# A change to a kernel

A Trainium2 kernel in raw Bass. Each change is traced through the code before it is run; then its result is given, and at the end why.

## The inputs

From the reference program:

~~~python
kernel_name = 'mk_vit_tower_postln_d1_tok_img768_r4_0dd60a'
~~~

The reference program's inputs, by name, type and shape:

~~~text
x: float32 [64, 224, 224, 3]
L0_tok_W: float32 [768, 192]
L0_tok_b: float32 [192]
L0_tok_class_token: float32 [192]
L0_tok_pos_emb: float32 [197, 192]
L0_attn_w_attn: float32 [192, 576]
L0_attn_b_attn: float32 [576]
L0_attn_w_proj: float32 [192, 192]
L0_attn_b_proj: float32 [192]
L0_ffn_Wg: float32 [192, 8]
L0_ffn_W1: float32 [8, 192, 1024]
L0_ffn_W2: float32 [8, 512, 192]
~~~

## The kernel

This version passes the check below. Parts that the changes do not touch are left out, as marked.

~~~python
from contextlib import ExitStack
import concourse.bass as bass
from concourse import mybir
F32 = mybir.dt.float32
F32R = mybir.dt.float32r
F16 = mybir.dt.float16
BF16 = mybir.dt.bfloat16
I32 = mybir.dt.int32
U32 = mybir.dt.uint32
ALU = mybir.AluOpType
ACT = mybir.ActivationFunctionType
AX = mybir.AxisListType
P = 128
B, T, C = 64, 197, 192
N = B * T
NH, HD = 12, 16
KT = 768 // P
C2 = C - P
NPAIR = B // 2
TI = T + 1
TP = 2 * TI
# ... lines 22 to 24 left out
E, K2 = 8, 2
# ... lines 26 to 28 left out
SEG = -(-CAP // TILE3) * TILE3
NSLOT = E * K2 * SEG
ROW = C + 2
FAR = 1.0e6
EPS = 1e-5
SCALE = HD ** -0.5
VW = HD + 1
# ... lines 36 to 52 stand in the diff
def uses(bank, stages, before=None):
    names = [n for _, _, n, _ in PIECES]
    upto = names.index(before) if before else len(names)
    return sum(1 for _, st, _, b in PIECES[:upto] if b == bank and st in stages)
# ... lines 57 to 64 left out
        for par in range(2):
# ... lines 66 to 68 left out
def wait(eng, sem, value):
    if not (isinstance(value, int) and value <= 0):
        eng.wait_ge(sem, value)
class Words:
    def __init__(self, eng, words):
        self.eng, self.words, self.n = eng, words, 0
    def wait(self, *waits):
        for sem, value in waits:
            wait(self.eng, sem, value)
        self.n += 1
        w = self.words
        self.eng.tensor_tensor(w[:, self.n:self.n + 1], w[:, 0:1], w[:, 0:1], ALU.add)
def is_step(n):
    return not isinstance(n, int) or 0 <= n < NSTEP
class Banks:
    def __init__(self, i, stages, full, drained):
        self.i, self.stages, self.full, self.drained = i, stages, full, drained
# ... lines 86 to 91 left out
    def wait_free(self, eng, name):
        wait(eng, self.drained[self.bank[name]], self.count(name))
    def wait_full(self, eng, name):
        wait(eng, self.full[self.bank[name]], self.count(name) + 1)
    def is_drained(self, name):
        return self.drained[self.bank[name]], self.count(name) + 1
    def wait_drained(self, eng, name):
        wait(eng, *self.is_drained(name))
class Chain:
    def __init__(self, eng, sem, base):
        self.eng, self.sem, self.base, self.n = eng, sem, base, 0
# ... lines 103 to 105 left out
    def sync(self):
        wait(self.eng, *self.last())
    def last(self):
        return self.sem, self.base + self.n
def repeat(ap, n):
    s = list(ap.shape)
    return ap.unsqueeze(1).broadcast_to([s[0], n] + s[1:])
def attention_block(nc, d):
    with ExitStack() as ctx:
        def sb(name, shape, dt):
# ... lines 116 to 130 stand in the diff
        ident = sb("ident", [P, P], F32)
        masks = sb("masks", [P, 4, P], BF16)
        identb, maskb, onesb, lowb = (masks[:, n, :] for n in range(4))
        iota8, kbase = sb("iota8", [P, E], F32), sb("kbase", [P, 4, K2], F32)
# ... lines 135 to 152 stand in the diff
        p32 = [sb(f"p32_{n}", [P, 2, TI + T1], F32) for n in range(2)]
        p_hi = [sb(f"p_hi{n}", [P, 2, TI + T1], F16) for n in range(2)]
        p_lo = [sb(f"p_lo{n}", [P, 2, TI + T1], F16) for n in range(2)]
        ys = sb("ys", [P, 2, NH, VW], F32)
        rden = sb("rden", [P, 2, NH], F32)
        y32 = [sb(f"y32_{n}", [P, 4, C], F32) for n in range(2)]
        y0_hi, y0_lo, y1 = (sb(n, [P, TP], F32R) for n in ("y0_hi", "y0_lo", "y1"))
# ... lines 160 to 164 left out
        logit, top = sb("logit", [P, 4, E], F32), sb("top", [P, 4, E], F32)
# ... lines 166 to 170 left out
        pos, po = sb("pos", [P, 4, K2 * E], F32), sb("po", [P, 4, K2 * E], F32)
        carry = sb("carry", [P, K2 * E], F32)
        dif, ex, den = (sb(n, [P, 4], F32) for n in ("dif", "ex", "den"))
        G = [ctx.enter_context(nc.psum_tensor(f"G{n}", [P, 512], F32)) for n in range(2)]
        PV = ctx.enter_context(nc.psum_tensor("PV", [P, 512], F32))
        MT = ctx.enter_context(nc.psum_tensor("MT", [P, 512], F32))
        S = ctx.enter_context(nc.psum_tensor("S", [P, 2, 512], F32))
        ST = ctx.enter_context(nc.psum_tensor("ST", [P, 2, 512], F32))
        s_w, s_const = sem("weights_loaded"), sem("constants_ready")
        s_whi, s_set = sem("weights_hi"), sem("buffers_set")
        s_blank, s_clear = sem("blank_ready"), sem("dram_cleared")
        full = [sem("general0_full"), sem("general1_full")]
# ... lines 183 to 190 stand in the diff
        s_mt, s_mrow = sem("max_turned"), sem("max_row_ready")
        s_st, s_exp = sem("turned_scores_full"), sem("exp_ready")
        s_mask, s_phi, s_plo = sem("p_masked"), sem("p_hi_ready"), sem("p_lo_ready")
# ... lines 194 to 225 stand in the diff
                    for n, (im, hf, _, _) in enumerate(TILES):
                        sp.dma_start(d["x1"][bass.ds(p * (2 * T) + (im * T + hf * P), REAL[n]), :],
                                     pay[par][0:REAL[n], n, 2:2 + C]).then_inc(s_st1[par], 16)
            run_bodies(sp, body)
            for par in range(2):
# ... lines 231 to 237 stand in the diff
                pool.memset(t[:], value).then_inc(s_set, 1)
            pool.wait_ge(s_set, SETS)
            words = Words(pool, word_p)
            for n in range(2):
# ... lines 242 to 249 stand in the diff
                        b = s % 2
                        words.wait((s_exp, n + 1))
                        pool.affine_select(out=p32[b][:, :, 0:P], in_=p32[b][:, :, 0:P],
                                           compare_op=ALU.is_ge, fill=0.0, base=0,
# ... lines 254 to 260 left out
                    if s < 8 and 4 in stages:
                        p, o = i - 3, 1 - par
                        t, k = s // 2, s % 2
                        if s == 0:
                            words.wait((s_clear, 16 * NCLEAR), (s_slot, p + 1))
                        first = 2 if k == 0 else 0
                        pool.indirect_dma_start(
                            d["lists"][:, :],
                            bass.IndirectOffsetOnAxis(ap=slot[o][0:REAL[t], t, k:k + 1], axis=0),
                            pay[o][0:REAL[t], t, first:first + ROW], None,
                            bounds_check=NSLOT - 1, oob_is_err=False).then_inc(s_sc[o], 16)
# ... lines 272 to 283 stand in the diff
                    pool.tensor_tensor(r3, v3, part[0], ALU.subtract).then_inc(s_vstep, 1)
                    pool.wait_ge(s_vhi, i * 2 + 2)
                    pool.tensor_tensor(part[2], r3, part[1], ALU.subtract).then_inc(s_vsplit, 1)
            run_bodies(pool, body)
            for par in range(2):
                pool.wait_ge(s_sc[par], NPAIR // 2 * 8 * 16)
        @block.scalar
        def _(act):
            act.wait_ge(s_blank, 2)
            act.wait_ge(s_set, SETS)
            for e in range(E):
                for k in range(K2):
                    at = (e * K2 + k) * SEG
                    dst = d["lists"][at:at + SEG, :].rearrange("(p a t) c -> p a (t c)", p=P, t=TRIES)
# ... lines 298 to 316 stand in the diff
            def hi_pair(g, name, dst, sem_):
                g.wait_full(act, name)
                act.activation(dst, G[g.bank[name]][:, 0:TP], ACT.Copy).then_inc(sem_, 1)
            def body(i, turn, par, stages):
                g = body_at(i)
                for s in range(STEPS):
# ... lines 323 to 327 left out
                    if (2 in stages or s < 2) and is_step(n - 2):
                        b = s % 2
                        act.wait_ge(s_st, n - 1)
                        wait(act, s_plo, n - 3)
# ... lines 332 to 346 stand in the diff
                            hi_pair(g, name, y1[:], s_hi3)
                        elif name[:2] == "QK":
                            t = int(name[2:])
                            g.wait_full(act, name)
                            act.activation(qk_hi[t][:], src[:, 0:TP], ACT.Identity,
                                           bias=bqk[:, t:t + 1]).then_inc(s_hi1, 1)
                        elif name[:2] == "SL" and int(name[2:]) % 2 == 0:
                            g.wait_full(act, name)
                            q = int(name[2:])
                            dst = qs if q % 4 < 2 else ks
                            act.activation(dst[par][:, 2 * (q // 4) + q % 2, :], src[:, 0:TP], ACT.Copy)\
                                .then_inc(drained[g.bank[name]], 1)
                        elif name == "TR0":
                            g.wait_full(act, name)
                            act.activation(xt0[:], src[:, 0:TP], ACT.Copy)\
                                .then_inc(drained[g.bank[name]], 1)
                        elif name == "TR1":
                            g.wait_full(act, name)
                            act.activation(xt1[:], src[0:C2, 0:TP], ACT.Copy)\
                                .then_inc(drained[g.bank[name]], 1)
# ... lines 367 to 369 left out
                    if s == 3 and 3 in stages:
                        act.wait_ge(s_y, (i - 1) * 2)
                        twice(y_twice, y32[par]).then_inc(s_ytwice, 1)
                    if (2 in stages or s < 2) and is_step(n - 2):
# ... lines 374 to 383 stand in the diff
            run_bodies(act, body)
# ... lines 385 to 392 stand in the diff
                for t, (_, _, col, rows) in enumerate(TILES):
                    mm = pe.transpose(G[b][0:width, col:col + rows],
                                      src[0:rows, t, first:first + width], ident[0:rows, 0:rows])
                mm.then_inc(full[b], 1)
            def five(out, lhs, rhs):
                for n in range(5):
                    mm = pe.matmul(out, lhs[n], rhs[n], start=(n == 0), stop=(n == 4))
                return mm
            def body(i, turn, par, stages):
                g = body_at(i)
                pb = 1 - par
                for s in range(STEPS):
# ... lines 405 to 407 left out
                    if 2 in stages:
                        if s == 0:
                            body_at(i - 1).wait_drained(pe, "SL10")
                            body_at(i - 1).wait_drained(pe, "SL11")
                        wait(pe, s_m, n)
                        for hh in range(2):
# ... lines 414 to 419 left out
                            mm = pe.matmul(S[0:T1, hh, 2 * P:2 * P + T1], identb[0:T1, 0:T1],
                                           maskb[0:T1, 0:T1], start=False, stop=True)
                        mm.then_inc(s_s, 1)
                    if (2 in stages or s < 1) and is_step(n - 1):
                        q = (s - 1) % 2
                        pe.wait_ge(s_m, n)
                        wait(pe, s_mrow, n - 1)
# ... lines 427 to 429 left out
                    if (2 in stages or s < 2) and is_step(n - 2):
# ... lines 431 to 435 left out
                        wait(pe, s_exp, n - 2)
                        for hh in range(2):
# ... lines 438 to 441 left out
                            pe.matmul(ST[0:T1, hh, TI:TI + T1], ks[b2][hp, j2, cc + P:cc + TI],
                                      qs[b2][hp, j2, cc + P:cc + TI], start=True, stop=False)
                            mm = pe.matmul(ST[0:T1, hh, TI:TI + T1], row2[:, hh, 0:T1],
                                           row[:, P:TI], start=False, stop=True)
                        mm.then_inc(s_st, 1)
                    for name in g.pieces(s):
# ... lines 448 to 470 stand in the diff
                                turned(g, name, y32[par], 0)
                            else:
                                pe.wait_ge(s_ytwice, i - 1)
                                turned(g, name, y_twice, 0)
                        elif name[:2] == "TR":
                            if name == "TR0":
                                pe.wait_ge(s_x1, i - 1)
                                turned(g, name, pay[par], 2)
                            else:
                                turned(g, name, pay[par], 2 + P, C2 + 2)
# ... lines 481 to 488 stand in the diff
                                 [wa_hi[:, 0, w], wa_hi[:, 0, w], wa_lo[:, 0, w], wa_hi[:, 1, w],
                                  wa_lo[:, 1, w]],
                                 [h0_hi[:], h0_lo[:], h0_hi[:], h1[:], h1[:]]).then_inc(full[b], 1)
                        elif name[:2] == "SL":
# ... lines 493 to 496 left out
                            for part in range(2):
                                mm = pe.matmul(G[b][:, 0:TP], sel[:, 4 * which + 2 * jj + part, :],
                                               (qk_lo if part else qk_hi)[t][:],
                                               start=(part == 0), stop=(part == 1))
# ... lines 501 to 515 stand in the diff
                                g.wait_drained(pe, "TY1")
                            g.wait_free(pe, name)
                            for hf in range(2):
                                _, _, col, rows = TILES[2 * int(name[2]) + hf]
                                c = slice(col, col + rows)
                                mm = five(G[b][0:rows, hf * C:(hf + 1) * C],
# ... lines 522 to 524 left out
                            mm.then_inc(full[b], 1)
                        elif name == "LG":
                            g.wait_drained(pe, "TR0")
                            g.wait_drained(pe, "TR1")
                            g.wait_free(pe, name)
                            for t, (_, _, col, rows) in enumerate(TILES):
                                o = G[b][0:rows, t * E:(t + 1) * E]
                                pe.matmul(o, xt0[:, col:col + rows], wg0[:], start=True, stop=False)
                                mm = pe.matmul(o, xt1[:, col:col + rows], wg1[:], start=False, stop=True)
                            mm.then_inc(full[b], 1)
                        elif name == "RT":
# ... lines 536 to 542 left out
                            pe.matmul(G[b][:, w:w + K2 * E], onesb, acc[:, 4], start=True, stop=True)\
                                .then_inc(full[b], 1)
                    if (2 in stages or s < 3) and is_step(n - 3):
# ... lines 546 to 549 left out
                        wait(pe, s_pvt, n - 3)
                        if s3 == 0:
                            pe.wait_ge(s_vsplit, i - (0 if s >= 3 else 1))
                        for hh in range(2):
# ... lines 554 to 561 left out
                            pe.matmul(o1, p_lo[q][:, hh, P:TI], v0, start=False, stop=False)
                            pe.matmul(o1, p_hi[q][0:T1, hh, TI:TI + T1], v1, start=False, stop=False)
                            mm = pe.matmul(o1, p_lo[q][0:T1, hh, TI:TI + T1], v1, start=False, stop=True)
                        mm.then_inc(s_pv, 1)
# ... lines 566 to 580 stand in the diff
            D3 = 23
            def rest(src, hi, lo, rows):
                return dve.tensor_tensor(lo[rows], src[rows, 0:TP], hi[rows].bitcast(F32), ALU.subtract)
            def body(i, turn, par, stages):
# ... lines 585 to 589 left out
                for s in range(STEPS):
                    n = (i - 1) * STEPS + s
                    if 2 in stages:
                        dve.wait_ge(s_s, n + 1)
                        wait(dve, s_mt, n - 1)
                        q = s % 2
                        dve.tensor_reduce(rmax[q][:, 0, :], S[:, :, 0:P], AX.X, ALU.max, negate=True)
                        dve.tensor_reduce(rmax[q][0:T1, 1, :], S[0:T1, :, P:P + TI], AX.X, ALU.max,
                                          negate=True).then_inc(s_m, 1)
                    for name in g.pieces(s):
                        b = g.bank[name]
# ... lines 601 to 624 stand in the diff
                            dve.wait_ge(s_hi1, i * 5 + (t + 3))
                            dve.scalar_tensor_tensor(
                                out=qk_lo[t][:], in0=src[:, 0:TP], scalar=bqk[:, t:t + 1],
                                in1=qk_hi[t][:].bitcast(F32), op0=ALU.add, op1=ALU.subtract)\
                                .then_inc(drained[b], 1)
                        elif name[:2] == "SL" and int(name[2:]) % 2 == 1:
                            g.wait_full(dve, name)
                            q = int(name[2:])
                            dst = qs if q % 4 < 2 else ks
                            dve.tensor_copy(dst[par][:, 2 * (q // 4) + q % 2, :], src[:, 0:TP])\
# ... lines 635 to 657 stand in the diff
                                g.wait_drained(dve, "PR1")
                                for t in range(4):
                                    ins = dve.bn_stats(stats[:, t, :], r[:, t, :])
                                ch.mark(ins)
                                words.wait(ch.last())
# ... lines 663 to 668 left out
                        elif name == "LG":
                            g.wait_full(dve, name)
                            lv = src[:, 0:4 * E].rearrange("p (a b e) -> p a b e", b=2, e=E)
                            dst = logit[:].rearrange("p (a b) e -> p a b e", b=2)
                            dve.tensor_copy(dst[:, :, 0], lv[:, :, 0])
                            dve.tensor_copy(dst[0:T1, :, 1], lv[0:T1, :, 1]).then_inc(drained[b], 1)
                            words.wait(g.is_drained("LG"))
# ... lines 676 to 678 left out
                            words.wait(ch.last())
# ... lines 680 to 698 left out
                        elif name == "RT":
# ... lines 700 to 705 left out
                            dve.tensor_tensor(carry[:], src[:, w:w + K2 * E], carry[:], ALU.add)\
                                .then_inc(drained[b], 1)
# ... lines 708 to 725 left out
                            ch.mark(dve.tensor_scalar(pb[:, :, 1], tid[:], float(N), None, ALU.add))
                            ch.sync()
                            ch.mark(dve.tensor_scalar(tid[:], tid[:], float(2 * T), None, ALU.add))
# ... lines 729 to 734 stand in the diff
                            dve.wait_ge(s_sc[par], (turn - 1) * 8 * 16)
                        dve.wait_ge(s_rstd, p + 1)
                        for t in range(4):
# ... lines 738 to 745 left out
                    if (2 in stages or s < 3) and is_step(n - 3):
# ... lines 747 to 749 left out
                        if j3 == 0:
                            wait(dve, s_y, (i - 1 if s >= 3 else i - 2) * 2 + im3)
# ... lines 752 to 756 left out
                        if j3 == 5:
# ... lines 758 to 760 left out
                            dve.reciprocal(rden[:], ys[:, :, :, HD]).then_inc(s_d2, 1)
# ... lines 762 to 769 left out
def expert_block(nc, d):
# ... lines 771 to 773 left out
    with ExitStack() as ctx:
        def sb(name, shape, dt):
            return ctx.enter_context(nc.sbuf_tensor(name, shape, dt))
        def sem(name):
            return ctx.enter_context(nc.semaphore(name))
        ident = sb("e_ident", [P, P], F32)
        word_p = sb("e_word", [1, NWORDS], F32)
        raw = [sb(f"e_raw{n}", [P, WCOLS], F32) for n in range(2)]
# ... lines 782 to 784 left out
        rows = [sb(f"rows{n}", [P, 3, ROW], F32) for n in range(2)]
        twice = [sb(f"twice{n}", [P, 3, P], F32) for n in range(2)]
        wt = [sb(f"wt{n}", [P, 3], F32) for n in range(4)]
# ... lines 788 to 797 left out
        XT = [ctx.enter_context(nc.psum_tensor(f"XT{n}", [P, 512], F32)) for n in range(2)]
# ... lines 799 to 803 left out
        s_whi, s_wlo = sem("e_weights_hi"), sem("e_weights_split")
        s_rows = [sem("rows0_loaded"), sem("rows1_loaded")]
        s_twice = sem("columns_twice")
        s_xt, s_xhi, s_split = sem("rows_turned"), sem("rows_hi"), sem("rows_split")
# ... lines 808 to 819 left out
        def parts(j, e):
            cols, to = weight_piece(j)
            src = raw[e][:, cols]
# ... lines 823 to 827 left out
        def _(sp):
# ... lines 829 to 845 left out
        def _(pool):
# ... lines 847 to 850 left out
            for j in range(10):
                src, hi, _ = parts(j, 0)
# ... lines 853 to 868 left out
            with pool.Fori(0, E // 2) as it:
                columns_twice(it, 0)
                for cc in range(NC2):
# ... lines 872 to 877 left out
                    src, hi, _ = parts(j, e)
# ... lines 879 to 887 left out
        def _(pe):
            pe.wait_ge(s_id, 16)
            def turn_rows(it, cc):
                x0, _, _ = layout(cc)
# ... lines 892 to 1028 left out
def last_block(nc, d, out):
    TPP = 6
    NB = 4
    NCH = N // (P * TPP) // NB * NB
    REST = N - NCH * P * TPP
    RT = 5
    RP = REST // RT
    assert RP * RT == REST and RP <= P
    with ExitStack() as ctx:
        def sb(name, shape, dt):
            return ctx.enter_context(nc.sbuf_tensor(name, shape, dt))
        def sem(name):
            return ctx.enter_context(nc.semaphore(name))
        a, y0, y1, o = ([sb(f"t_{name}_{n}", [P, TPP, C], F32) for n in range(NB)]
# ... lines 1043 to 1047 left out
        half = sb("t_half", [P, TPP], F32)
# ... lines 1049 to 1069 left out
        def _(sp):
            def body(c, turn, q, rows, t):
                wait(sp, s_o, c - (NB - 1))
                for dst, v, ap, f in ((a, x_v, d["x1"], 0), (y0, y0_v, d["y"], 0), (y1, y1_v, d["y"], N)):
                    src = v[c] if rows == P else rest(ap, f)
# ... lines 1075 to 1077 left out
        def _(pool):
# ... lines 1079 to 1095 left out
        def _(dve):
# ... lines 1097 to 1123 left out
        def _(act):
            def body(c, turn, q, rows, t):
                wait(act, s_st[q], turn * 16)
                act.wait_ge(s_shift, c + 1)
                for n in range(t):
                    ins = act.activation(o[q][0:rows, n, :], a[q][0:rows, n, :], ACT.Identity,
                                         bias=shift[q][0:rows, n:n + 1], scale=rstd[q][0:rows, n:n + 1])
                ins.then_inc(s_o, 1)
                act.wait_ge(s_o, c + 1)
                dst = out_v[c] if rows == P else rest(out, 0)
                act.dma_start(dst, o[q][0:rows, 0:t, :]).then_inc(s_st[q], 16)
# ... lines 1135 to 1137 left out
def build(nc, d, out):
    d = dict(d)
    d["x1"] = nc.dram_tensor("x1_tokens", [N, C], F32).ap()
    d["lists"] = nc.dram_tensor("expert_lists", [NSLOT, ROW], F32).ap()
# ... lines 1142 to 1145 left out
def kernel(x, L0_tok_W, L0_tok_b, L0_tok_class_token, L0_tok_pos_emb, L0_attn_w_attn,
           L0_attn_b_attn, L0_attn_w_proj, L0_attn_b_proj, L0_ffn_Wg, L0_ffn_W1, L0_ffn_W2):
    import ml_dtypes
    import numpy as np
    import concourse.bacc as bacc
    from concourse.bass_utils import run_bass_kernel_spmd
    f32, bf16 = np.float32, ml_dtypes.bfloat16
# ... lines 1153 to 1179 stand in the diff
    wexp = np.stack([np.concatenate([
        feature_tiles(w1[e % E]).reshape(P, -1),
        w2[e % E].reshape(HM, P, C).transpose(1, 0, 2).reshape(P, -1)], axis=1) for e in range(E + 2)])
    ins["wexp"] = wexp
    sel = np.zeros((P, 2, 2, 2, P), bf16)
    for jj in range(2):
        for hh in range(2):
            for r in range(4):
                for e in range(HD):
                    src, dst = HD * (2 * jj + hh) + e, 64 * hh + HD * r + e
# ... lines 1190 to 1205 left out
    for name, value in ins.items():
# ... lines 1207 to 1213 left out
~~~

## The check

Each version is built for the chip and then run in the instruction-level simulator with its race detector on. The run must end, and the outputs must be finite and agree with the reference within bounds. A version can fail by a data race, a semaphore race, a deadlock, NaN or inf, wrong values, a read of memory that it has not written, or a refusal by the build. The simulator fills memory that was never written with NaN and refuses most reads of bytes that still belong to an earlier tile. The race detector takes semaphore waits and drains, with what follows from them, as order. Queue order serves between TensorE's matmuls and transposes, except in the row-tile case below; on another engine it does not order a compute instruction's write after an earlier compute instruction's read, whatever the distance. It also counts as data races, when nothing orders them, two engines on one PSUM bank and 32-partition quadrant, reads included; two matmuls from different row tiles of one tiling mode into one bank and quadrant; and two Pool instructions in which different Q7 cores both read or both write the same 16 partitions, the cores being counted from each operand's start partition. A wait on an engine's compute instruction covers its earlier compute instructions. Most reads of SBUF or PSUM bytes last written under another tensor's name are refused, padding included.

## Change 1, to the kernel above

~~~diff
--- before.py
+++ after.py
@@ -36,17 +36,17 @@
 HM = HID // P
 WCOLS = 2 * 2 * HID + HM * C
 NWORDS = 256
-TRIES = 5
+TRIES = 3
 TILES = [(im, hf, im * TI + hf * P, T1 if hf else P) for im in range(2) for hf in range(2)]
 REAL = [T - P if hf else P for _, hf, _, _ in TILES]
 PIECES = [
-    (0, 1, "E0", 0), (1, 1, "E1", 1), (2, 1, "TX0", 0), (2, 1, "TX1", 1),
+    (0, 1, "E0", 0), (1, 1, "E1", 1),
     (3, 1, "QK0", 0), (3, 1, "QK1", 1), (4, 3, "TY0", 0), (4, 3, "TY1", 1),
     (4, 1, "QK2", 0), (5, 3, "PR0", 1), (5, 1, "SL0", 0), (5, 1, "SL1", 1), (6, 3, "PR1", 0),
-    (6, 1, "SL2", 1), (6, 1, "SL3", 0), (7, 1, "SL4", 1), (7, 1, "SL5", 0),
-    (8, 3, "TR0", 1), (8, 3, "TR1", 0), (8, 1, "SL6", 1), (8, 1, "SL7", 0),
-    (9, 3, "LG", 1), (9, 1, "SL8", 0), (9, 1, "SL9", 1), (10, 1, "SL10", 0), (10, 1, "SL11", 1),
-    (11, 3, "RT", 0), (11, 1, "V0", 1), (11, 1, "V1", 0),
+    (6, 1, "SL2", 1), (6, 1, "SL3", 0), (7, 1, "SL4", 1), (7, 1, "SL5", 0), (7, 1, "V0", 1),
+    (8, 3, "TR0", 0), (8, 3, "TR1", 1), (8, 1, "SL6", 0), (8, 1, "SL7", 1),
+    (9, 3, "LG", 0), (9, 1, "SL8", 1), (9, 1, "V1", 0), (10, 1, "SL9", 1), (10, 1, "SL10", 0),
+    (10, 1, "V2", 1), (11, 3, "RT", 0), (11, 1, "SL11", 1), (11, 1, "V3", 0),
 ]
 def stages_of(i):
     return tuple(k for k in (1, 2, 3, 4) if 0 <= i - (k - 1) < NPAIR)
@@ -116,15 +116,14 @@
             return ctx.enter_context(nc.sbuf_tensor(name, shape, dt))
         def sem(name):
             return ctx.enter_context(nc.semaphore(name))
-        raw = sb("raw", [P, 2 * 3 * C + 2 * C], F32)
-        wtok = sb("wtok", [P, KT, C], F32)
-        wa_hi, wa_lo = sb("wa_hi", [P, 2, 3 * C], F32R), sb("wa_lo", [P, 2, 3 * C], F32R)
+        wtok_hi, wtok_lo = (sb(n, [P, KT, 2 * P], F32R) for n in ("wtok_hi", "wtok_lo"))
+        wa_hi, wa_lo = sb("wa_hi", [P, 2, 4 * C], F32R), sb("wa_lo", [P, 2, 4 * C], F32R)
         wp_hi, wp_lo = sb("wp_hi", [P, 2, C], F32R), sb("wp_lo", [P, 2, C], F32R)
         wg0, wg1 = sb("wg0", [P, E], F32), sb("wg1", [C2, E], F32)
         bqk = sb("bqk", [P, 3], F32)
-        bv, bp = sb("bv", [P, C], F32), sb("bp", [P, C], F32)
-        postab, biastab = sb("postab", [P, 2, C], F32), sb("biastab", [P, 2, C], F32)
-        addend = sb("addend", [P, 2, C], F32)
+        bvp = sb("bvp", [P, 2 * C], F32)
+        postab, biastab = sb("postab", [P, 2, TI], F32), sb("biastab", [P, 2, TI], F32)
+        addend = sb("addend", [P, 2, TI], F32)
         selb = sb("selb", [P, 8 * P], BF16)
         sel = sb("sel", [P, 8, P], F32R)
         row2b, row2 = sb("row2b", [2, 2 * P], BF16), sb("row2", [2, 2, P], F32R)
@@ -135,18 +134,21 @@
         valid, tid = sb("valid", [P, 4], F32), sb("tid", [P, 4], F32)
         half = sb("half", [P, 4], F32)
         blank = sb("blank", [P, K2, TRIES, ROW], F32)
-        zeros = sb("zeros", [P, 7 * C], F32)
+        zeros = sb("zeros", [P, C], F32)
         word_v, word_p = sb("word_v", [1, NWORDS], F32), sb("word_p", [1, NWORDS], F32)
         x = [sb(f"x{n}", [P, KT, TP], F32) for n in range(2)]
-        h = sb("h", [P, 4, C], F32)
-        hb = [sb(f"hb{n}", [P, 4, C], F32) for n in range(2)]
+        x_hi, x_lo = (sb(n, [P, KT, TP], F32R) for n in ("x_hi", "x_lo"))
+        ht = [sb(f"ht{n}", [P, TP], F32) for n in range(2)]
         h0_hi, h0_lo, h1 = (sb(n, [P, TP], F32R) for n in ("h0_hi", "h0_lo", "h1"))
         qk_hi = [sb(f"qk_hi{n}", [P, TP], F32R) for n in range(3)]
         qk_lo = [sb(f"qk_lo{n}", [P, TP], F32R) for n in range(3)]
         qs = [sb(f"qs{n}", [P, NH // 2, TP], F32R) for n in range(2)]
         ks = [sb(f"ks{n}", [P, NH // 2, TP], F32R) for n in range(2)]
-        v32, vrest = sb("v32", [P, 4, C], F32), sb("vrest", [P, 4, C], F32)
-        h_twice, y_twice = sb("h_twice", [P, 4, P], F32), sb("y_twice", [P, 4, P], F32)
+        vh = [sb(f"vh{n}", [P, 4, 2 * C], F32) for n in range(2)]
+        raw = x[1][:].rearrange("p a b -> p (a b)")[:, 0:2 * 5 * C]
+        wtok = vh[1][:].rearrange("p a b -> p (a b)").rearrange("p (a b) -> p a b", a=KT)
+        assert 4 * 2 * C == KT * 2 * P
+        vrest, y_twice = sb("vrest", [P, 4, C], F32), sb("y_twice", [P, 4, P], F32)
         vs = [sb(f"vs{n}", [P, 4, NH, 3, VW], BF16) for n in range(2)]
         rmax = [sb(f"rmax{n}", [P, 2, 2], F32) for n in range(2)]
         maxrow = [sb(f"maxrow{n}", [2, TI], F32R) for n in range(2)]
@@ -183,8 +185,9 @@
         drained = [sem("general0_drained"), sem("general1_drained")]
         s_x = [sem("x0_loaded"), sem("x1_loaded")]
         s_hi1, s_hi3 = sem("hi_part1"), sem("hi_part3")
-        s_htwice, s_ytwice = sem("h_columns_twice"), sem("y_columns_twice")
-        s_hb, s_vstep, s_vsplit = sem("h_plus_bias"), sem("v_rest"), sem("v_split")
+        s_ytwice = sem("y_columns_twice")
+        s_xhi, s_xlo, s_hlo = sem("x_hi_part"), sem("x_split"), sem("h_split")
+        s_vstep, s_vsplit = sem("v_rest"), sem("v_split")
         s_vhi = sem("v_rounded")
         s_d2, s_d3 = sem("vector_step2"), sem("vector_step3")
         s_s, s_m = sem("scores_full"), sem("max_ready")
@@ -194,32 +197,37 @@
         s_pv, s_pvt, s_y = sem("pv_full"), sem("pv_taken"), sem("y_ready")
         s_var, s_rstd = sem("variance_ready"), sem("rstd_ready")
         s_dif, s_ex = sem("gate_difference"), sem("gate_exp")
+        s_wsplit, s_vhset = sem("weights_split"), sem("vh1_set")
         s_x1, s_slot = sem("x1_ready"), sem("slots_ready")
         s_st1 = [sem("x1_stored0"), sem("x1_stored1")]
         s_sc = [sem("rows_scattered0"), sem("rows_scattered1")]
-        loads = [(wtok, "wtok"), (raw, "raw"), (wg0, "wg0"), (wg1, "wg1"), (bqk, "bqk"),
-                 (bv, "bv"), (bp, "bp"), (postab, "pos"), (biastab, "bias"), (selb, "sel"),
+        loads = [(wg0, "wg0"), (wg1, "wg1"), (bqk, "bqk"),
+                 (bvp, "bvp"), (postab, "pos"), (biastab, "bias"), (selb, "sel"),
                  (row2b, "row2"), (ident, "ident"), (masks, "masks"), (iota8, "iota8"),
                  (kbase, "kbase"), (valid, "valid"), (tid, "tid")]
-        SETS = 18
-        NCLEAR = E * K2 + 5
-        READY = 6
+        SETS = 17
+        NCLEAR = E * K2 + 1
+        READY = 5
+        XSTEPS = range(4, 4 + KT)
         def body_at(i):
             return Banks(i, stages_of(i) if isinstance(i, int) else (1, 2, 3, 4), full, drained)
         def v_parts(par):
-            part = [vs[par][:, :, :, c, 0:HD].rearrange("p t h e -> p (t h) e") for c in range(3)]
-            return (part, v32[:].rearrange("p t (h e) -> p (t h) e", e=HD),
-                    vrest[:].rearrange("p t (h e) -> p (t h) e", e=HD))
+            part = [vs[par][:, :, :, c, 0:HD] for c in range(3)]
+            return (part, vh[par][:, :, 0:C].rearrange("p t (h e) -> p t h e", e=HD),
+                    vrest[:].rearrange("p t (h e) -> p t h e", e=HD))
         block = ctx.enter_context(nc.Block())
         @block.sync
         def _(sp):
+            sp.dma_start(wtok, d["wtok"]).then_inc(s_w, 16)
+            sp.dma_start(raw, d["raw"]).then_inc(s_w, 16)
             for dst, name in loads:
                 sp.dma_start(dst[:], d[name]).then_inc(s_w, 16)
+            sp.dma_start(x[0][:], d["xt"][0]).then_inc(s_x[0], 16)
+            sp.wait_ge(s_wsplit, 1)
             def body(i, turn, par, stages):
                 if 1 in stages:
-                    if not isinstance(i, int) or i >= 2:
-                        body_at(i - 2).wait_full(sp, "E1")
-                    sp.dma_start(x[par][:], d["xt"][i]).then_inc(s_x[par], 16)
+                    wait(sp, s_xlo, i * KT)
+                    sp.dma_start(x[1 - par][:], d["xt"][i + 1]).then_inc(s_x[1 - par], 16)
                 if 3 in stages:
                     p = i - 2
                     sp.wait_ge(s_x1, p + 1)
@@ -231,7 +239,7 @@
                 sp.wait_ge(s_st1[par], NPAIR // 2 * 4 * 16)
         @block.gpsimd
         def _(pool):
-            for t, value in ((h, 0.0), (v32, 0.0), (logit, 0.0), (r, 0.0), (ys, 1.0), (half, -0.5),
+            for t, value in ((vh[0], 0.0), (logit, 0.0), (r, 0.0), (ys, 1.0), (half, -0.5),
                              (acc, 0.0), (carry, 0.0), (zeros, 0.0), (p32[0], 0.0), (p32[1], 0.0),
                              (pay[0], 0.0), (pay[1], 0.0), (vs[0], 0.0), (vs[1], 0.0), (blank, 0.0),
                              (word_v, 0.0), (word_p, 0.0)):
@@ -242,8 +250,15 @@
                 pool.memset(vs[n][:, :, :, 0, HD:VW], 1.0).then_inc(s_const, 1)
                 c = ROW - 1 if n == 0 else 1
                 pool.memset(blank[:, n, :, c:c + 1], FAR).then_inc(s_blank, 1)
+            def x_rest(p, q, k):
+                pool.wait_ge(s_xhi, p * KT + (k + 1))
+                pool.tensor_tensor(x_lo[:, k], x[q][:, k], x_hi[:, k].bitcast(F32), ALU.subtract)\
+                    .then_inc(s_xlo, 1)
+            pool.wait_ge(s_wsplit, 1)
+            pool.memset(vh[1][:], 0.0).then_inc(s_vhset, 1)
+            for k in range(KT):
+                x_rest(0, 0, k)
             def body(i, turn, par, stages):
-                g = body_at(i)
                 for s in range(STEPS):
                     n = (i - 1) * STEPS + s - 2
                     if (2 in stages or s < 2) and is_step(n):
@@ -272,12 +287,12 @@
                     if s == 7 and 3 in stages:
                         pool.wait_ge(s_var, i - 1)
                         pool.tensor_tensor(rstd[:], rstd[:], half[:], ALU.pow).then_inc(s_rstd, 1)
-                    if s == 7 and 1 in stages:
-                        g.wait_drained(pool, "E1")
-                        if 3 in stages:
-                            g.wait_drained(pool, "PR1")
-                        pool.tensor_tensor(hb[par][:], h[:], repeat(bp[:], 4), ALU.add)\
-                            .then_inc(s_hb, 1)
+                    if s == 1 and 1 in stages:
+                        pool.wait_ge(s_hi1, i * 5 + 1)
+                        pool.tensor_tensor(h0_lo[:], ht[0][:], h0_hi[:].bitcast(F32), ALU.subtract)\
+                            .then_inc(s_hlo, 1)
+                    if s in XSTEPS and 1 in stages:
+                        x_rest(i + 1, 1 - par, s - XSTEPS[0])
                 if 1 in stages:
                     part, v3, r3 = v_parts(par)
                     pool.wait_ge(s_vhi, i * 2 + 1)
@@ -298,19 +313,23 @@
                     src = blank[:, k].rearrange("p t c -> p (t c)")
                     act.dma_start(dst, repeat(src, SEG // P // TRIES)).then_inc(s_clear, 16)
             yd = d["y"].rearrange("(p t) c -> p (t c)", p=P)
-            for q in range(4):
-                dst = yd[:, q * 49 * C:(q + 1) * 49 * C].rearrange("p (a c) -> p a c", c=7 * C)
-                act.dma_start(dst, repeat(zeros[:], 7)).then_inc(s_clear, 16)
-            act.dma_start(yd[:, 196 * C:197 * C], zeros[:, 0:C]).then_inc(s_clear, 16)
-            act.wait_ge(s_w, 16 * len(loads))
+            act.dma_start(yd.rearrange("p (a c) -> p a c", c=C), repeat(zeros[:], K2 * N // P))\
+                .then_inc(s_clear, 16)
+            act.wait_ge(s_w, 16 * (len(loads) + 2))
             act.activation(sel[:].rearrange("p a b -> p (a b)"), selb[:], ACT.Copy).then_inc(s_const, 1)
             act.activation(row2[:].rearrange("p a b -> p (a b)"), row2b[:], ACT.Copy)\
                 .then_inc(s_const, 1)
-            a = 2 * 3 * C
+            a = 2 * 4 * C
             act.activation(wa_hi[:].rearrange("p a b -> p (a b)"), raw[:, 0:a], ACT.Copy)\
                 .then_inc(s_whi, 1)
             act.activation(wp_hi[:].rearrange("p a b -> p (a b)"), raw[:, a:], ACT.Copy)\
                 .then_inc(s_whi, 1)
+            act.activation(wtok_hi[:], wtok, ACT.Copy).then_inc(s_whi, 1)
+            def x_round(q, k):
+                act.activation(x_hi[:, k], x[q][:, k], ACT.Copy).then_inc(s_xhi, 1)
+            act.wait_ge(s_x[0], 16)
+            for k in range(KT):
+                x_round(0, k)
             def twice(dst, src):
                 return act.activation(dst[:].rearrange("p t (a b) -> p t a b", a=2),
                                       src[:, :, P:C].unsqueeze(2).broadcast_to([P, 4, 2, C2]), ACT.Copy)
@@ -332,15 +351,12 @@
                         act.activation(p32[b][:, :, 0:TI], ST[:, :, 0:TI], ACT.Exp, scale=SCALE)
                         act.activation(p32[b][0:T1, :, TI:TI + T1], ST[0:T1, :, TI:TI + T1],
                                        ACT.Exp, scale=SCALE).then_inc(s_exp, 1)
-                    if s == 2 and 1 in stages:
-                        g.wait_drained(act, "E1")
-                        twice(h_twice, h).then_inc(s_htwice, 1)
                     for name in g.pieces(s):
                         src = G[g.bank[name]]
-                        if name == "TX0":
-                            hi_pair(g, name, h0_hi[:], s_hi1)
-                        elif name == "TX1":
-                            hi_pair(g, name, h1[:], s_hi1)
+                        if name[0] == "E":
+                            g.wait_drained(act, name)
+                            k = int(name[1])
+                            act.activation((h0_hi, h1)[k][:], ht[k][:], ACT.Copy).then_inc(s_hi1, 1)
                         elif name == "TY0":
                             hi_pair(g, name, y0_hi[:], s_hi3)
                         elif name == "TY1":
@@ -374,10 +390,16 @@
                         act.wait_ge(s_mask, n * 2 - 2)
                         wait(act, s_pv, n - 3)
                         act.activation(p_hi[s % 2][:], p32[s % 2][:], ACT.Copy).then_inc(s_phi, 1)
+                    if s in XSTEPS and 1 in stages:
+                        k = s - XSTEPS[0]
+                        if k == 0:
+                            g.wait_full(act, "E1")
+                            act.wait_ge(s_x[1 - par], (turn + 1 + par) * 16)
+                        x_round(1 - par, k)
                 if 1 in stages:
                     part, v3, r3 = v_parts(par)
-                    g.wait_drained(act, "V0")
-                    g.wait_drained(act, "V1")
+                    g.wait_drained(act, "V2")
+                    g.wait_drained(act, "V3")
                     act.activation(part[0], v3, ACT.Copy).then_inc(s_vhi, 1)
                     act.wait_ge(s_vstep, i + 1)
                     act.activation(part[1], r3, ACT.Copy).then_inc(s_vhi, 1)
@@ -385,8 +407,9 @@
             act.wait_ge(s_clear, 16 * NCLEAR)
         @block.tensor
         def _(pe):
-            pe.wait_ge(s_w, 16 * len(loads))
+            pe.wait_ge(s_w, 16 * (len(loads) + 2))
             pe.wait_ge(s_const, READY)
+            pe.wait_ge(s_wsplit, 1)
             def turned(g, name, src, first, width=P):
                 g.wait_free(pe, name)
                 b = g.bank[name]
@@ -448,23 +471,16 @@
                         b = g.bank[name]
                         if name[0] == "E":
                             if name == "E0":
-                                pe.wait_ge(s_x[par], (turn + 1) * 16)
+                                pe.wait_ge(s_xlo, (i + 1) * KT)
                             g.wait_free(pe, name)
-                            for hf in range(2):
-                                _, _, col, rows = TILES[2 * int(name[1]) + hf]
-                                for k in range(KT):
-                                    mm = pe.matmul(G[b][0:rows, hf * C:(hf + 1) * C],
-                                                   x[par][:, k, col:col + rows], wtok[:, k, :],
-                                                   start=(k == 0), stop=(k == KT - 1))
+                            w = slice(int(name[1]) * P, (int(name[1]) + 1) * P)
+                            for k in range(KT):
+                                for c, (wt, xp) in enumerate(((wtok_hi, x_hi), (wtok_lo, x_hi),
+                                                              (wtok_hi, x_lo))):
+                                    mm = pe.matmul(G[b][:, 0:TP], wt[:, k, w], xp[:, k],
+                                                   start=(k == 0 and c == 0),
+                                                   stop=(k == KT - 1 and c == 2))
                             mm.then_inc(full[b], 1)
-                        elif name[:2] == "TX":
-                            if name == "TX0":
-                                g.wait_drained(pe, "E0")
-                                g.wait_drained(pe, "E1")
-                                turned(g, name, h, 0)
-                            else:
-                                pe.wait_ge(s_htwice, i + 1)
-                                turned(g, name, h_twice, 0)
                         elif name[:2] == "TY":
                             if name == "TY0":
                                 pe.wait_ge(s_y, (i - 1) * 2)
@@ -481,8 +497,7 @@
                         elif name[:2] == "QK":
                             t = int(name[2])
                             if t == 0:
-                                g.wait_drained(pe, "TX0")
-                                g.wait_drained(pe, "TX1")
+                                pe.wait_ge(s_hlo, (i + 1) * 2)
                             g.wait_free(pe, name)
                             w = slice(t * P, (t + 1) * P)
                             five(G[b][:, 0:TP],
@@ -501,15 +516,16 @@
                             mm.then_inc(full[b], 1)
                         elif name[0] == "V":
                             g.wait_free(pe, name)
-                            for hf in range(2):
-                                _, _, col, rows = TILES[2 * int(name[1]) + hf]
-                                c = slice(col, col + rows)
-                                w = slice(2 * C, 3 * C)
-                                mm = five(G[b][0:rows, hf * C:(hf + 1) * C],
-                                          [h0_hi[:, c], h0_lo[:, c], h0_hi[:, c], h1[:, c], h1[:, c]],
-                                          [wa_hi[:, 0, w], wa_hi[:, 0, w], wa_lo[:, 0, w],
-                                           wa_hi[:, 1, w], wa_lo[:, 1, w]])
-                            mm.then_inc(full[b], 1)
+                            _, _, col, rows = TILES[int(name[1])]
+                            c = slice(col, col + rows)
+                            w, v = slice(2 * C, 4 * C), slice(2 * C, 3 * C)
+                            out, outv = G[b][0:rows, 0:2 * C], G[b][0:rows, 0:C]
+                            pe.matmul(out, h0_hi[:, c], wa_hi[:, 0, w], start=True, stop=False)
+                            pe.matmul(outv, h0_hi[:, c], wa_lo[:, 0, v], start=False, stop=False)
+                            pe.matmul(out, h0_lo[:, c], wa_hi[:, 0, w], start=False, stop=False)
+                            pe.matmul(outv, h1[:, c], wa_lo[:, 1, v], start=False, stop=False)
+                            pe.matmul(out, h1[:, c], wa_hi[:, 1, w], start=False, stop=True)\
+                                .then_inc(full[b], 1)
                         elif name[:2] == "PR":
                             if name == "PR0":
                                 g.wait_drained(pe, "TY0")
@@ -566,15 +582,17 @@
             run_bodies(pe, body)
         @block.vector
         def _(dve):
-            dve.wait_ge(s_w, 16 * len(loads))
+            dve.wait_ge(s_w, 16 * (len(loads) + 2))
             dve.tensor_tensor(addend[:], postab[:], biastab[:], ALU.add).then_inc(s_const, 1)
-            dve.wait_ge(s_whi, 2)
-            a = 2 * 3 * C
+            dve.wait_ge(s_whi, 3)
+            dve.tensor_tensor(wtok_lo[:], wtok, wtok_hi[:].bitcast(F32), ALU.subtract)
+            a = 2 * 4 * C
             dve.tensor_tensor(wa_lo[:].rearrange("p a b -> p (a b)"), raw[:, 0:a],
                               wa_hi[:].rearrange("p a b -> p (a b)").bitcast(F32), ALU.subtract)
             dve.tensor_tensor(wp_lo[:].rearrange("p a b -> p (a b)"), raw[:, a:],
                               wp_hi[:].rearrange("p a b -> p (a b)").bitcast(F32), ALU.subtract)\
-                .then_inc(s_const, 1)
+                .then_inc(s_wsplit, 1)
+            dve.wait_ge(s_vhset, 1)
             dve.wait_ge(s_set, SETS)
             dve.wait_ge(s_const, READY)
             words = Words(dve, word_v)
@@ -601,24 +619,17 @@
                         src = G[b]
                         if name[0] == "E":
                             g.wait_full(dve, name)
-                            if name == "E0":
-                                wait(dve, s_hb, i)
-                            for hf in range(2):
-                                t = 2 * int(name[1]) + hf
-                                rows = TILES[t][3]
-                                ins = dve.scalar_tensor_tensor(
-                                    out=h[0:rows, t, :], in0=src[0:rows, hf * C:(hf + 1) * C],
-                                    scalar=1.0 / 255.0, in1=addend[0:rows, hf, :],
-                                    op0=ALU.mult, op1=ALU.add)
-                            ins.then_inc(drained[b], 1)
-                        elif name in ("TX0", "TX1", "TY0", "TY1"):
+                            k = int(name[1])
+                            wait(dve, s_hlo, i * 2)
+                            dve.scalar_tensor_tensor(
+                                out=ht[k][:].rearrange("p (a b) -> p a b", a=2),
+                                in0=src[:, 0:TP].rearrange("p (a b) -> p a b", a=2),
+                                scalar=1.0 / 255.0, in1=repeat(addend[:, k], 2),
+                                op0=ALU.mult, op1=ALU.add).then_inc(drained[b], 1)
+                        elif name[:2] == "TY":
                             k = int(name[2])
-                            if name[1] == "X":
-                                dve.wait_ge(s_hi1, i * 5 + (k + 1))
-                                hi, lo = (h0_hi, h0_lo) if k == 0 else (h1, h1)
-                            else:
-                                dve.wait_ge(s_hi3, p * 2 + (k + 1))
-                                hi, lo = (y0_hi, y0_lo) if k == 0 else (y1, y1)
+                            dve.wait_ge(s_hi3, p * 2 + (k + 1))
+                            hi, lo = (y0_hi, y0_lo) if k == 0 else (y1, y1)
                             rest(src, hi, lo, every if k == 0 else upper).then_inc(drained[b], 1)
                         elif name[:2] == "QK":
                             t = int(name[2])
@@ -635,23 +646,19 @@
                                 .then_inc(drained[b], 1)
                         elif name[0] == "V":
                             g.wait_full(dve, name)
-                            wait(dve, s_vsplit, i)
-                            for hf in range(2):
-                                t = 2 * int(name[1]) + hf
-                                rows = TILES[t][3]
-                                ins = dve.tensor_tensor(v32[0:rows, t, :],
-                                                        src[0:rows, hf * C:(hf + 1) * C],
-                                                        bv[0:rows, :], ALU.add)
-                            ins.then_inc(drained[b], 1)
+                            wait(dve, s_vsplit, i - 1)
+                            t = int(name[1])
+                            rows = TILES[t][3]
+                            dve.tensor_tensor(vh[par][0:rows, t, :], src[0:rows, 0:2 * C],
+                                              bvp[0:rows, :], ALU.add).then_inc(drained[b], 1)
                         elif name[:2] == "PR":
                             g.wait_full(dve, name)
-                            wait(dve, s_hb, i - 1)
                             for hf in range(2):
                                 t = 2 * int(name[2]) + hf
                                 rows = TILES[t][3]
                                 ins = dve.tensor_tensor(r[0:rows, t, :],
                                                         src[0:rows, hf * C:(hf + 1) * C],
-                                                        hb[par][0:rows, t, :], ALU.add)
+                                                        vh[par][0:rows, t, C:2 * C], ALU.add)
                             ins.then_inc(drained[b], 1)
                             if name == "PR1":
                                 g.wait_drained(dve, "PR0")
@@ -729,6 +736,10 @@
                             dve.tensor_tensor(pb[:, :, 0], ex[:], pb[:, :, C + 2], ALU.mult)\
                                 .then_inc(s_slot, 1)
                             assert ch.n == D3, ch.n
+                    if s == 2 and 1 in stages:
+                        dve.wait_ge(s_hi1, i * 5 + 2)
+                        dve.tensor_tensor(h1[C2:P], ht[1][C2:P], h1[C2:P].bitcast(F32), ALU.subtract)\
+                            .then_inc(s_hlo, 1)
                     if s == 7 and 3 in stages:
                         if not isinstance(i, int) or p >= 2:
                             dve.wait_ge(s_st1[par], (turn - 1) * 4 * 16)
@@ -1153,27 +1164,28 @@
     ins = {}
     px = np.asarray(x).reshape(B, 14, 16, 14, 16, 3).transpose(2, 4, 5, 0, 1, 3)
     px = px.reshape(KT, P, NPAIR, 2, T - 1)
-    xt = np.zeros((NPAIR, P, KT, 2, TI), f32)
-    xt[..., 1:T] = px.transpose(2, 1, 0, 3, 4)
-    ins["xt"] = xt.reshape(NPAIR, P, KT, TP)
-    ins["wtok"] = np.asarray(L0_tok_W).reshape(KT, P, C).transpose(1, 0, 2)
+    xt = np.zeros((NPAIR + 1, P, KT, 2, TI), f32)
+    xt[:NPAIR, ..., 1:T] = px.transpose(2, 1, 0, 3, 4)
+    ins["xt"] = xt.reshape(NPAIR + 1, P, KT, TP)
+    twice = np.concatenate([np.arange(C), np.arange(P, C)])
+    ins["wtok"] = np.asarray(L0_tok_W)[:, twice].reshape(KT, P, 2 * P).transpose(1, 0, 2)
     def feature_tiles(w):
         return np.stack([w[:P], np.concatenate([w[P:], w[P:]])], axis=1)
     heads = np.arange(C).reshape(3, 64)
     order = np.concatenate([np.concatenate([g, C + g]) for g in heads] + [2 * C + np.arange(C)])
     wa, ba = np.asarray(L0_attn_w_attn)[:, order], np.asarray(L0_attn_b_attn)[order]
     wp, bp = np.asarray(L0_attn_w_proj), np.asarray(L0_attn_b_proj)
+    wa = np.concatenate([wa, np.eye(C, dtype=f32)], axis=1)
     ins["raw"] = np.concatenate([feature_tiles(wa).reshape(P, -1), feature_tiles(wp).reshape(P, -1)], axis=1)
     ins["bqk"] = ba[:2 * C].reshape(3, P).T
-    ins["bv"] = np.broadcast_to(ba[2 * C:], (P, C))
-    ins["bp"] = np.broadcast_to(bp, (P, C))
-    def token_tiles(t):
-        full = np.zeros((2 * P, C), f32)
-        full[:T] = t
-        return full.reshape(2, P, C).transpose(1, 0, 2)
-    ins["pos"] = token_tiles(np.asarray(L0_tok_pos_emb))
-    ins["bias"] = token_tiles(np.concatenate([np.asarray(L0_tok_class_token)[None],
-                                              np.broadcast_to(np.asarray(L0_tok_b), (T - 1, C))]))
+    ins["bvp"] = np.broadcast_to(np.concatenate([ba[2 * C:], bp]), (P, 2 * C))
+    def image_columns(t):
+        full = np.zeros((C, TI), f32)
+        full[:, :T] = t.T
+        return feature_tiles(full)
+    ins["pos"] = image_columns(np.asarray(L0_tok_pos_emb))
+    ins["bias"] = image_columns(np.concatenate([np.asarray(L0_tok_class_token)[None],
+                                                np.broadcast_to(np.asarray(L0_tok_b), (T - 1, C))]))
     wg = np.asarray(L0_ffn_Wg)
     ins["wg0"], ins["wg1"] = wg[:P], wg[P:]
     w1, w2 = np.asarray(L0_ffn_W1), np.asarray(L0_ffn_W2)
~~~

### Trace

1. Hunks in order.
   - TRIES goes from 5 to 3. TX pieces go, V splits into four, and some banks swap.
   - Buffers: `raw` and `wtok` become views of `x[1]` and `vh[1]`. New: `wtok_hi/lo`, `x_hi/lo`, `ht`, `vh`. `wa_*` widens to 4C. `h`, `hb`, `v32`, `h_twice` go.
   - Semaphores: `s_xhi`, `s_xlo`, `s_hlo`, `s_wsplit`, `s_vhset` come. `s_htwice`, `s_hb` go.
   - Counts: SETS 17, NCLEAR 17, READY 5. `v_parts` has four dims.
   - SP loads pair i+1. Pool gains `x_rest`, `h0_lo` and the `vh[1]` memset. ACT gains `x_round` and rounds `ht`.
   - PE: three-term E, V with identity columns. DVE: E into `ht`, V into `vh`, PR from `vh`, low half of `h1`.
   - Host: transposed tables, doubled columns, an extra `xt` pair.

2. Counts. The memset list holds vh0, logit, r, ys, half, acc, carry, zeros, two p32, two pay, two vs, blank and two words: 17. `s_const` gets 2 from Pool, 2 from ACT and 1 from DVE: 5. Clears are 16 + 1. `s_w` waits add 2 for the two separate loads. `s_hi1` gets E0, E1, QK0-2: 5 per body, matching `i * 5 + (t + 3)`. All agree.

3. Clearing. `yd` has 2·12608/128 = 197 groups of C, and `repeat(zeros[:], 197)` matches. That is 25216 runs, about 1576 per engine, far under 65,535. TRIES must divide SEG//P; the lines fixing CAP and TILE3 are left out. The expert rows are `[P, 3, ROW]`, which suggests a tile of 3 × 128, and then 3 divides. Not decided by printed lines, but nothing points against it.

4. The views. `raw` needs 1920 words of 2376 in `x[1]`; `wtok` needs 1536 of 1536 in `vh[1]`. Does anything overwrite them early? ACT reads both and raises `s_whi` to 3. DVE waits for 3, does the three subtractions, and the last increments `s_wsplit`. SP waits on that before loading `x[1]`, and Pool before the `vh[1]` memset. DVE waits `s_vhset` before its pieces. The tensor names remain `x1` and `vh1`, so no foreign-name read. Closed.

5. x buffers. Body 0 loads `x[1]` with pair 1, and ACT waits `s_x[1]` ≥ (0+1+0)·16 = 16. Body 1 loads `x[0]` with pair 2, ACT waits (0+1+1)·16 = 32, the initial load having given 16. Body 31 (turn 15, par 1) waits 17·16, with `xt[32]` present since the host makes NPAIR+1. SP in body i waits `s_xlo` ≥ 6i, which covers Pool's reads of pair i-1. ACT's reads of it precede through `s_xhi`.

6. `x_hi`/`x_lo` have one buffer each. ACT overwrites pair i from step 4 after `g.wait_full(act, "E1")`. E0 and E1 matmuls are then complete, since PE finishes in order. E0 waited `s_xlo` ≥ 6(i+1), so Pool's reads of `x_hi` are also done. Pool writes `x_lo` behind `s_xhi` ≥ 6(i+1)+k+1, inheriting this. Closed.

7. `ht`, `h0`, `h1`. DVE's E write waits `s_hlo` ≥ 2i, covering Pool's and DVE's reads of pair i-1; both followed ACT through `s_hi1`. ACT writes `h0_hi` and `h1` after `wait_drained`. That chain passes E's full, behind all V and QK matmuls of pair i-1. Pool writes `h0_lo` behind `s_hi1` ≥ 5i+1. DVE's `h1[64:128]` is behind 5i+2. QK0 waits `s_hlo` ≥ 2i+2, which needs both engines.
   Can the two incrementers of `s_hlo` be confused? Pool's increment for body i+1 needs E0 drained by DVE in that body. DVE's E0 write there waits `s_hlo` ≥ 2(i+1), so both body-i increments have landed. Closed.

8. Bank chain. Each piece waits free for all earlier uses of its bank, so ACT and DVE increments of `drained` stay in sequence. The E bank is now read by DVE alone, and ACT reads `ht`. V0 on bank 1 comes after SL4. TR0, LG and RT on bank 0 and TR1 on bank 1 are counted by name from the table. LG waits TR0 and TR1.

9. `vh[par]` in body i: PR reads pair i-2's C:2C at steps 5 and 6, and V writes from step 7. DVE queue order does not cover this write after a read. V0 and V1 write tiles 0 and 1, read by PR0 on bank 1. PE's wait for bank 1 before V0 covers PR0's drain, and DVE waits V0 full. V2 and V3 write tiles 2 and 3, read by PR1; DVE itself executes `g.wait_drained(dve, "PR1")`. ACT and Pool reads of pair i-2 finish at `s_vsplit` = i-1, exactly what is awaited. Closed.

10. The weaker `s_vsplit` wait: does it uncover `vrest`, a single buffer? Pool reads r3 for part 2 in body i-1 and rewrites it in body i. Formerly DVE's V wait for i supplied order. Now PE at s3 == 0, step 3, executes `pe.wait_ge(s_vsplit, i - 0)`. V2 and V3 follow at steps 10 and 11, then drained, ACT, `s_vhi` ≥ 2i+1, Pool. Body 0 has no predecessor, and bodies 1 to 31 have stage 2. Closed by that PE line.

11. Deadlock. Pool at step s masks first and runs `x_rest` after; ACT's `p_hi` waits the mask and then rounds x. Pool at step 1 waits ACT's E0 of step 0. E0 of body i needs `x_rest` from body i-1, step 9, which depends on nothing in body i. No cycle.

12. Values. Tile 1 columns are features 128-191 twice, so `h1` becomes high half over low half. V's sum over `[v | identity]` gives h exactly to hi+lo, and `bvp` adds the projection bias to it. `outv` lies inside `out`, whose first matmul has start and whose last has stop; width 384 fits one bank. Column 0 holds the class token with zero pixels, column 197 is all zero. The x·w product lacks only lo·lo.

13. Legality. Pool operands are in SBUF at partition 0. `[P,4,12,16]` has three free dims, fitting the 3-D patterns of tensor_tensor that the Trainium skill gives. `h1[64:]` inputs share a start quadrant. Pool writing an F32R output is new in `attention_block`; the Trainium skill does not say it is refused.

14. Space. Added: 12288 + 3072 + 144 + 19008 + 3168 + 12288 = 49968 B. Removed: 7680 + 4608 + 3104 + 4608 + 3072 + 6144 + 3072 + 2048 = 34336 B. Growth is 15632 B. The visible tensors with r, pay and xt estimated come to about 207000 of about 212,800 B. The left-out ones look like small statistics and routing arrays of perhaps 2 to 3 KB. The total cannot be fully formed; it looks tight but fitting.

15. No fault was found. The riskiest access is the rewrite of `vrest` under the looser V wait, closed by PE's step-3 wait on `s_vsplit`. What remains is the unseen part of the SBUF total and the divisor of SEG. The forecast is a pass.

Verdict before the run: it passes the check (chance of passing: 85 in 100).

### Result

The version passed the check.

## Why change 1 passed

A near version failed with a data race:

~~~text
RaceCondition: Serialization hazard (Pool instruction with Q7 core 4 reading SBUF partitions 64-79 then Pool instruction with Q7 core 0 reading SBUF partitions 64-79): the earlier instruction is Pool instruction #34 and engine Pool is only synchronized with Pool instructions through #33 when the current instruction issues; two Q7 cores both reading, or both writing, the same 16 SBUF partitions at the same time can corrupt data and hang the Pool engine (seen on trn2 hardware). Make the Pool engine wait for the earlier instruction's completion before it issues the current one.
Earlier instruction:
[cut]
~~~

From that version to this one:

~~~diff
--- before.py
+++ after.py
@@ -288,9 +288,7 @@
                         pool.wait_ge(s_var, i - 1)
                         pool.tensor_tensor(rstd[:], rstd[:], half[:], ALU.pow).then_inc(s_rstd, 1)
-                    if s in (1, 2) and 1 in stages:
-                        k = s - 1
-                        hi, lo = (h0_hi[:], h0_lo[:]) if k == 0 else (h1[C2:P], h1[C2:P])
-                        pool.wait_ge(s_hi1, i * 5 + (k + 1))
-                        pool.tensor_tensor(lo, ht[k][k * C2:P], hi.bitcast(F32), ALU.subtract)\
+                    if s == 1 and 1 in stages:
+                        pool.wait_ge(s_hi1, i * 5 + 1)
+                        pool.tensor_tensor(h0_lo[:], ht[0][:], h0_hi[:].bitcast(F32), ALU.subtract)\
                             .then_inc(s_hlo, 1)
                     if s in XSTEPS and 1 in stages:
@@ -739,4 +737,8 @@
                                 .then_inc(s_slot, 1)
                             assert ch.n == D3, ch.n
+                    if s == 2 and 1 in stages:
+                        dve.wait_ge(s_hi1, i * 5 + 2)
+                        dve.tensor_tensor(h1[C2:P], ht[1][C2:P], h1[C2:P].bitcast(F32), ALU.subtract)\
+                            .then_inc(s_hlo, 1)
                     if s == 7 and 3 in stages:
                         if not isinstance(i, int) or p >= 2:
~~~

The easiest place to break was the low half of `h1`, which occupies partitions 64-127. The near version computed it on Pool from `ht[k][k * C2:P]` and `h1[C2:P]`, with k = 1. By the rule stated in the check, Q7 cores are counted from the operand's start partition, so core 0 read partitions 64-79.

The message says core 4 had just read those partitions in Pool instruction #34, while Pool was synchronized only through #33. That earlier instruction's text is cut. It is likely a 128-partition operation starting at 0. The near version's `pool.wait_ge(s_hi1, i * 5 + (k + 1))` waits on ScalarE's rounding, not on completion of Pool's own preceding instruction.

The passing version keeps on Pool only `h0_lo[:], ht[0][:], h0_hi[:]`, which start at 0, so each core keeps its own partitions. VectorE does the upper half with `dve.tensor_tensor(h1[C2:P], ht[1][C2:P], ...)` after `dve.wait_ge(s_hi1, i * 5 + 2)`, which puts it after ScalarE's write of `h1`. ScalarE had waited for E1's drain. Both inputs start at 64, in one quadrant. PE's `pe.wait_ge(s_hlo, (i + 1) * 2)` requires both increments before QK0.

On a chip. No chip run of this version is shown, and a pass in the simulator leaves that open.

The trace in hindsight. Steps 7 and 13 carry the decision. Step 7 orders the two `s_hlo` increments of one body before those of the next; step 13 notes "Pool operands are in SBUF at partition 0" but never connects this with Q7 cores, so the real hazard was met only in part. Step 10's closing line for `vrest` holds on recount.

Step 14 is false: it removes "7680" bytes for `raw`. The old buffer was 8·192 = 1536 words, 6144 bytes; 7680 is the new view. Removed is 32800, and growth is 17168, not "15632 B".

Step 3's divisor and step 14's total of about 207000 rested on left-out lines. Step 13 applied a VectorE layout to Pool and left F32R output open. The pass settles these as accepted by the build and check.

To carry over. When part of a computation moves to Pool on a slice such as `[C2:P]`, compare the start partition of each operand with those of neighbouring Pool instructions, and look for a wait on Pool's own completion between them.
